# A change to a kernel

A Trainium2 kernel in Tile. Each change is traced through the code before it is run; then its result is given, and at the end why.

## The inputs

From the reference program:

~~~python
kernel_name = 'mk_seq_postln_d1_jaxref_r8_14a54f'
~~~

The reference program's inputs, by name, type and shape:

~~~text
L0_attn_hidden_states: float32 [2, 512, 512]
L0_attn_Wq: float32 [512, 4096]
L0_attn_Wk: float32 [512, 1024]
L0_attn_Wv: float32 [512, 1024]
L0_attn_Wo: float32 [4096, 512]
L0_ffn_W_base: float32 [512, 512]
L0_ffn_b_base: float32 [512]
L0_ffn_W_router: float32 [8, 512]
L0_ffn_b_router: float32 [8]
L0_ffn_lora_A: float32 [8, 512, 16]
L0_ffn_lora_B: float32 [8, 16, 512]
~~~

## The kernel

This version passes the check below.

~~~python
from contextlib import ExitStack, nullcontext
import concourse.bass as bass
import concourse.tile as tile
from concourse import mybir
from concourse.masks import make_identity
from concourse._compat import with_exitstack
F32 = mybir.dt.float32
F32R = mybir.dt.float32r
F16 = mybir.dt.float16
I32 = mybir.dt.int32
AF = mybir.ActivationFunctionType
ALU = mybir.AluOpType
AX = mybir.AxisListType
P = 128
NB, S, HID = 2, 512, 512
NT = S // P
KC = HID // P
NG = 8
HPG = 4
NE, NR = 8, 16
NRAW = 4
NW = 11
NQ = 6
SCALE = float(P) ** -0.5
NEG = -1.0e30
BIG = 3.0e38
EPS = 1e-5
@with_exitstack
def kernel_body(
    ctx: ExitStack,
    tc: tile.TileContext,
    x: bass.AP,
    wq: bass.AP,
    wk: bass.AP,
    wv: bass.AP,
    wo: bass.AP,
    w_base: bass.AP,
    b_base: bass.AP,
    w_router: bass.AP,
    b_router: bass.AP,
    lora_a: bass.AP,
    lora_b: bass.AP,
    out: bass.AP,
):
    nc = tc.nc
    const = ctx.enter_context(tc.tile_pool(name="const", bufs=1))
    sb = ctx.enter_context(tc.tile_pool(name="sb", bufs=1))
    ps = ctx.enter_context(tc.tile_pool(name="ps", bufs=1, space=bass.MemoryType.PSUM))
    x_rows = x.rearrange("b (t p) d -> (b t) p d", p=P)
    out_rows = out.rearrange("b (t p) d -> (b t) p d", p=P)
    warm = const.tile([P, S], mybir.dt.bfloat16, tag="warm", name="warm")
    nc.vector.memset(warm, 0.0)
    wps = ps.tile([P, S], F32, tag="PV", name="wps", bufs=1)
    for j in range(6):
        nc.tensor.matmul(wps, warm[:, :P], warm, start=True, stop=True)
    ident = const.tile([P, P], F32, tag="ident", name="ident")
    make_identity(nc, ident)
    mask = const.tile([P, S], F32, tag="mask", name="mask")
    nc.gpsimd.memset(mask, 0.0)
    nc.gpsimd.affine_select(
        out=mask[:, S - P : S], in_=mask[:, S - P : S], pattern=[[-1, P]],
        compare_op=ALU.is_ge, fill=NEG, base=0, channel_multiplier=1,
    )
    cmh = const.tile([P, 1], F32, tag="cmh", name="cmh")
    nc.gpsimd.memset(cmh, -0.5)
    xT = {}
    acc = {}
    def f(ap):
        return ap.bitcast(F32)
    hist = []
    def sync_load(dst, src):
        with tc.issue_after(hist[-2]) if len(hist) > 1 else nullcontext():
            return nc.sync.dma_start(dst, src)
    def sync_transpose(dst, src):
        hist.append(nc.sync.dma_start_transpose(dst, src).ins)
    def load_raw(src, name):
        raw = sb.tile([P, 512], F32, tag="raw", name=f"raw_{name}", bufs=NRAW)
        view = raw if len(src.shape) == 2 else raw.rearrange("p (a c) -> p a c", a=src.shape[1])
        sync_load(view, src)
        return view
    def split(hi, lo, view, fast=False):
        if fast:
            nc.scalar.copy(hi, view)
        else:
            nc.gpsimd.tensor_scalar(hi, view, 1.0, 1.0, ALU.mult, ALU.mult)
        (nc.vector if fast else nc.gpsimd).tensor_tensor(lo, view, f(hi), ALU.subtract)
    def load_split(hi, lo, src, name):
        split(hi, lo, load_raw(src, name))
    W = {}
    def weight(g, b, j, fast=False):
        name = f"w{g}_{b}_{j}"
        if j < 4:
            c0 = (g * HPG + j) * P
            src = wq[:, c0 : c0 + P]
        elif j < 6:
            src = (wk, wv)[j - 4][:, g * P : (g + 1) * P]
        else:
            r0 = (g * HPG + j - 6) * P
            src = wo[r0 : r0 + P, :]
        if j < 6:
            src = src.rearrange("(c p) d -> p c d", p=P)
        view = load_raw(src, name)
        def finish():
            shape = [P, 2, KC, P] if j < 6 else [P, 2, HID]
            w2 = sb.tile(shape, F32R, tag="w", name=name, bufs=NW)
            split(w2[:, 0], w2[:, 1], view, fast)
            W[(g, b, j)] = w2
        return finish
    def mm3(dst, pairs, first=True, last=True):
        n = len(pairs)
        for j, (a, b) in enumerate(pairs):
            nc.tensor.matmul(dst, a, b, start=first and j == 0, stop=last and j == n - 1)
    def split_psum(hl, psrc):
        nc.scalar.copy(hl[:, 0, :], psrc)
        nc.vector.tensor_tensor(hl[:, 1, :], psrc, f(hl[:, 0, :]), ALU.subtract)
    KT, QT, VT = {}, {}, {}
    def project(dst, g, b, j):
        w2, x2 = W.pop((g, b, j)), xT[b]
        pairs = []
        for c in range(KC):
            xh, xl = x2[:, 0, c, :], x2[:, 1, c, :]
            pairs += [(w2[:, 0, c, :], xh), (w2[:, 0, c, :], xl), (w2[:, 1, c, :], xh)]
        mm3(dst, pairs)
    def proj_k(g, b):
        pk = ps.tile([P, S], F32, tag="pj", name=f"pk{g}_{b}", bufs=2)
        project(pk, g, b, 4)
        k2 = sb.tile([P, 2, S], F32R, tag="K", name=f"k{g}_{b}", bufs=2)
        split_psum(k2, pk)
        kf = sb.tile([P, P], F32, tag="KF", name=f"kf{g}_{b}", bufs=2)
        nc.scalar.copy(kf, pk[:, :P])
        KT[(g, b)] = (k2, kf)
    def proj_q(g, b, h):
        pq = ps.tile([P, S], F32, tag="pj", name=f"pq{g}_{b}_{h}", bufs=2)
        project(pq, g, b, h)
        q2 = sb.tile([P, 2, S - P], F32R, tag="Q", name=f"q{g}_{b}_{h}", bufs=NQ)
        split_psum(q2, pq[:, P:])
        qf = sb.tile([P, P], F32, tag="QF", name=f"qf{g}_{b}_{h}", bufs=NQ)
        nc.scalar.copy(qf, pq[:, :P])
        QT[(g, b, h)] = (q2, qf)
    def proj_v(g, b):
        pv = ps.tile([P, S], F32, tag="pj", name=f"pvp{g}_{b}", bufs=2)
        project(pv, g, b, 5)
        st = sb.tile([P, 4], F32, tag="vst", name=f"vst{g}_{b}", bufs=3)
        nc.vector.tensor_reduce(st[:, 0:1], pv, AX.X, ALU.max, apply_absolute_value=True)
        nc.vector.tensor_scalar(
            st[:, 1:2].bitcast(I32), st[:, 0:1].bitcast(I32), 0x7F800000, None, ALU.bitwise_and
        )
        nc.vector.tensor_scalar(
            st[:, 2:3], st[:, 1:2], 2.0 ** -96, 2.0 ** -14, ALU.max, ALU.mult
        )
        nc.vector.reciprocal(st[:, 3:4], st[:, 2:3])
        nc.vector.tensor_scalar(st[:, 1:2], st[:, 2:3], 2.0 ** -15, None, ALU.mult)
        v2 = sb.tile([P, 2, S], F16, tag="V2", name=f"v2{g}_{b}")
        nc.scalar.activation(v2[:, 0, :], pv, AF.Copy, scale=st[:, 3:4])
        nc.vector.scalar_tensor_tensor(v2[:, 1, :], pv, st[:, 3:4], v2[:, 0, :], ALU.mult, ALU.subtract)
        vt = sb.tile([P, 2 * NT, P], F16, tag="VT", name=f"vt{g}_{b}", bufs=2)
        sync_transpose(vt, v2.rearrange("p a s -> p (a s)"))
        VT[(g, b)] = (vt, st)
    PT = {}
    def unit_a(g, b, i):
        n = P * (i + 1)
        k2, kf = KT[(g, b)]
        phl = sb.tile([P, 2, HPG, n], F16, tag="PHL", name=f"phl{g}_{b}_{i}", bufs=2)
        es = []
        st = sb.tile([P, 4, HPG], F32, tag="ast", name=f"ast{g}_{b}_{i}", bufs=3)
        for h in range(HPG):
            q2, qf = QT[(g, b, h)]
            sc = ps.tile([P, S], F32, tag="S", name=f"s{g}_{b}_{i}_{h}", bufs=4)
            if i == 0:
                mm3(sc[:, :n], [(qf, kf)])
            else:
                qs = slice((i - 1) * P, i * P)
                mm3(sc[:, :n], [
                    (q2[:, 0, qs], k2[:, 0, :n]),
                    (q2[:, 0, qs], k2[:, 1, :n]),
                    (q2[:, 1, qs], k2[:, 0, :n]),
                ])
            nc.vector.tensor_tensor_reduce(
                out=sc[:, :n], in0=sc[:, :n], in1=mask[:, S - n :], scale=-SCALE, scalar=BIG,
                op0=ALU.add, op1=ALU.min, accum_out=st[:, 0, h : h + 1],
            )
            nc.scalar.activation(
                sc[:, :n], sc[:, :n], AF.Exp, bias=st[:, 0, h : h + 1], scale=-1.0, accum_out=st[:, 1, h : h + 1]
            )
            es.append(sc)
            if h % 2 == 0:
                continue
            nc.vector.reciprocal(st[:, 2, h - 1 : h + 1], st[:, 1, h - 1 : h + 1])
            for j in (h - 1, h):
                r15 = st[:, 3, j : j + 1]
                nc.vector.tensor_scalar(r15, st[:, 2, j : j + 1], 32768.0, None, ALU.mult)
                nc.scalar.activation(phl[:, 0, j, :], es[j][:, :n], AF.Copy, scale=r15)
                nc.vector.scalar_tensor_tensor(
                    phl[:, 1, j, :], es[j][:, :n], r15, phl[:, 0, j, :], ALU.mult, ALU.subtract
                )
        pt = sb.tile([P, 2, HPG, i + 1, P], F16, tag="PT", name=f"pt{g}_{b}_{i}", bufs=2)
        sync_transpose(
            pt.rearrange("p a h t q -> p (a h t) q"), phl.rearrange("p a h n -> p (a h n)")
        )
        PT[(g, b, i)] = pt
    OT = {}
    def unit_b(g, b, i):
        vt, st = VT[(g, b)]
        pt = PT.pop((g, b, i))
        pv = ps.tile([P, HPG, P], F32, tag="PV", name=f"pv{g}_{b}_{i}")
        pairs = []
        for kt in range(i + 1):
            vh, vl = vt[:, kt, :], vt[:, NT + kt, :]
            pairs += [(vh, pt[:, 0, :, kt, :]), (vh, pt[:, 1, :, kt, :]), (vl, pt[:, 0, :, kt, :])]
        mm3(pv, pairs)
        o2 = sb.tile([P, 2, HPG, P], F32R, tag="O", name=f"o{g}_{b}_{i}", bufs=2)
        nc.scalar.activation(o2[:, 0], pv, AF.Copy, scale=st[:, 1:2])
        nc.vector.scalar_tensor_tensor(o2[:, 1], pv, st[:, 1:2], f(o2[:, 0]), ALU.mult, ALU.subtract)
        OT[(g, b, i)] = o2
    def unit_c(g, b, i):
        o2 = OT.pop((g, b, i))
        pw = ps.tile([P, HID], F32, tag="wo", name=f"pw{g}_{b}_{i}", bufs=1)
        pairs = []
        for h in range(HPG):
            w2 = W[(g, b, 6 + h)]
            pairs += [(o2[:, 0, h, :], w2[:, 0, :]), (o2[:, 0, h, :], w2[:, 1, :]), (o2[:, 1, h, :], w2[:, 0, :])]
        mm3(pw, pairs)
        a = acc[b * NT + i]
        nc.vector.tensor_tensor(a, a, pw, ALU.add)
    F = {}
    NL = NE * NR + NE
    def ffn_setup():
        base = [sb.tile([P, KC, HID], F32R, tag=f"base{q}", name=f"base{q}") for q in range(2)]
        lar = sb.tile([P, KC, NL], F32, tag="lar", name="lar")
        F["base"], F["lar"] = base, lar
        for ob in range(4):
            raw = sb.tile([P, 512], F32, tag="acc", name=f"rawb{ob}", bufs=8)
            sync_load(raw, w_base[ob * P : (ob + 1) * P, :])
            pt = ps.tile([P, KC, P], F32, tag="pj", name=f"wbt{ob}", bufs=2)
            for c in range(KC):
                nc.tensor.transpose(pt[:, c, :], raw[:, c * P : (c + 1) * P], ident)
            hi, lo = (base[q][:, :, ob * P : (ob + 1) * P] for q in range(2))
            nc.scalar.copy(hi, pt)
            nc.vector.tensor_tensor(lo, pt, f(hi), ALU.subtract)
        raw = sb.tile([P, 512], F32, tag="xf", name="rawr")
        sync_load(raw[:NE, :], w_router)
        pt = ps.tile([P, KC, NE], F32, tag="pj", name="wrt", bufs=2)
        for c in range(KC):
            nc.tensor.transpose(pt[:, c, :], raw[:NE, c * P : (c + 1) * P], ident[:NE, :NE])
        nc.scalar.copy(lar[:, :, NE * NR :], pt)
        for c in range(KC):
            sync_load(
                lar[:, c, : NE * NR].rearrange("p (e r) -> p e r", e=NE),
                lora_a[:, c * P : (c + 1) * P, :].rearrange("e p r -> p e r"),
            )
        lb = sb.tile([P, 2, HID], F32R, tag="lorab", name="lorab")
        load_split(lb[:, 0, :], lb[:, 1, :], lora_b.rearrange("e r o -> (e r) o"), "lorab")
        F["lb"] = lb
        bias = sb.tile([P, HID + NE], F32, tag="ffnbias", name="ffnbias")
        sync_load(bias[:, :HID], b_base.rearrange("(o n) -> o n", o=1).broadcast_to([P, HID]))
        sync_load(bias[:, HID:], b_router.rearrange("(o n) -> o n", o=1).broadcast_to([P, NE]))
        F["bias"] = bias
        kk = sb.tile([P, NE], F32, tag="karr", name="karr")
        for e in range(NE):
            nc.gpsimd.memset(kk[:, e : e + 1], float(e + 1))
        F["k"] = kk
    def behind(engine):
        return tc.issue_after(next(i for i in reversed(nc.cur_bb.bb.instructions) if i.engine == engine))
    def layernorm(dst, src, name, tail):
        st = sb.tile([P, 12], F32, tag="lnst", name=f"ln{name}", bufs=2)
        nc.vector.bn_stats(st[:, 0:6], src)
        nc.vector.bn_aggr(st[:, 6:8], st[:, 0:6])
        nc.vector.tensor_scalar(st[:, 9:10], st[:, 7:8], EPS, None, ALU.add)
        with tc.high_priority():
            nc.gpsimd.tensor_tensor(st[:, 8:9], st[:, 9:10], cmh, ALU.pow)
        yield
        with nullcontext() if tail else behind(mybir.EngineType.DVE):
            nc.vector.tensor_scalar(dst, src, st[:, 6:7], st[:, 8:9], ALU.subtract, ALU.mult)
    def ffn(t, tail):
        base, lar, lb, bias, kk = F["base"], F["lar"], F["lb"], F["bias"], F["k"]
        a = acc[t]
        yield from layernorm(a, a, f"a{t}", tail)
        px = ps.tile([P, KC, P], F32, tag="S" if tail else "wo", name=f"px{t}", bufs=4 if tail else 1)
        for c in range(KC):
            nc.tensor.transpose(px[:, c, :], a[:, c * P : (c + 1) * P], ident)
        xf = sb.tile([P, KC, P], F32, tag="xf", name=f"xf{t}")
        x2 = sb.tile([P, 2, KC, P], F32R, tag="x2", name=f"x2{t}")
        nc.scalar.copy(xf, px)
        nc.scalar.copy(x2[:, 0], px)
        nc.vector.tensor_tensor(x2[:, 1], px, f(x2[:, 0]), ALU.subtract)
        nc.gpsimd.tensor_tensor(a, a, bias[:, :HID], ALU.add)
        yield
        pb = ps.tile([P, NL], F32, tag="S" if tail else "pj", name=f"pb{t}", bufs=4 if tail else 2)
        mm3(pb, [(xf[:, c, :], lar[:, c, :]) for c in range(KC)])
        def base_part():
            pa = ps.tile([P, HID], F32, tag="pj", name=f"pa{t}", bufs=2)
            pairs = []
            for c in range(KC):
                xh, xl = x2[:, 0, c, :], x2[:, 1, c, :]
                pairs += [(xh, base[0][:, c, :]), (xh, base[1][:, c, :]), (xl, base[0][:, c, :])]
            mm3(pa, pairs, last=False)
            return pa
        if tail:
            pa = base_part()
        r = sb.tile([P, 6, NE], F32, tag="rt", name=f"rt{t}", bufs=2)
        s = sb.tile([P, 4], F32, tag="rs", name=f"rs{t}", bufs=2)
        z, zs, zc, sup, tmp, w = (r[:, j, :] for j in range(6))
        nc.vector.tensor_tensor(z, pb[:, NE * NR :], bias[:, HID:], ALU.add)
        nc.vector.max(zs, z)
        nc.vector.tensor_tensor_scan(zc, zs, zs, 0.0, ALU.add, ALU.bypass)
        nc.vector.tensor_tensor(tmp, zs, kk, ALU.mult)
        nc.vector.scalar_tensor_tensor(sup, tmp, 1.0, zc, ALU.add, ALU.is_gt, accum_out=s[:, 0:1])
        nc.vector.scalar_tensor_tensor(tmp, kk, s[:, 0:1], zc, ALU.is_equal, ALU.mult, accum_out=s[:, 1:2])
        nc.vector.reciprocal(s[:, 3:4], s[:, 0:1])
        nc.vector.tensor_scalar(s[:, 2:3], s[:, 1:2], -1.0, s[:, 3:4], ALU.add, ALU.mult)
        nc.vector.tensor_scalar(w, z, s[:, 2:3], 0.0, ALU.subtract, ALU.max)
        hw = sb.tile([P, NE, NR], F32, tag="hw", name=f"hw{t}")
        nc.vector.tensor_tensor(
            hw, pb[:, : NE * NR].rearrange("p (e r) -> p e r", e=NE),
            w.unsqueeze(2).broadcast_to([P, NE, NR]), ALU.mult,
        )
        yield
        ph = ps.tile([P, P], F32, tag="S" if tail else "wo", name=f"phw{t}", bufs=4 if tail else 1)
        nc.tensor.transpose(ph, hw.rearrange("p e r -> p (e r)"), ident)
        h2 = sb.tile([P, 2, P], F32R, tag="h2", name=f"h2{t}")
        split_psum(h2, ph)
        yield
        if not tail:
            pa = base_part()
        mm3(pa, [(h2[:, 0, :], lb[:, 0, :]), (h2[:, 0, :], lb[:, 1, :]), (h2[:, 1, :], lb[:, 0, :])], first=False)
        nc.vector.tensor_tensor(a, a, pa, ALU.add)
        y = sb.tile([P, HID], F32, tag="E", name=f"y{t}", bufs=4)
        yield from layernorm(y, a, f"b{t}", tail)
        nc.sync.dma_start(out_rows[t], y)
        yield
    live = []
    def step_ffn(one=False):
        for gen in live[:1] if one else live[::-1]:
            if next(gen, "end") == "end":
                live.remove(gen)
    def transpose_x(b, t):
        px = ps.tile([P, KC, P], F32, tag=("PV", "pj")[t % 2] if b else "S", name=f"xt{b}_{t}", bufs=1 + t % 2 if b else 4)
        for c in range(KC):
            nc.tensor.transpose(px[:, c, :], acc[b * NT + t][:, c * P : (c + 1) * P], ident)
        hi, lo = (xT[b][:, q, :, t * P : (t + 1) * P] for q in range(2))
        return (
            nc.scalar.copy(hi, px).ins,
            nc.vector.tensor_tensor(lo, px, f(hi), ALU.subtract).ins,
        )
    def load_x(b):
        for t in range(b * NT, b * NT + NT):
            acc[t] = sb.tile([P, HID], F32, tag="acc", name=f"acc{t}", bufs=8)
            if b == 0 and t % 2:
                nc.scalar.dma_start(acc[t], x_rows[t])
            else:
                sync_load(acc[t], x_rows[t])
        xT[b] = sb.tile([P, 2, KC, S], F32R, tag="xT", name=f"xT{b}")
    groups = [(g, b) for b in range(NB) for g in range(NG)]
    units = [(g, b, i if (g, b) != groups[-1] else NT - 1 - i) for g, b in groups for i in range(NT)]
    load_x(0)
    first = [weight(0, 0, 4)]
    first += [weight(0, 0, j, fast=True) for j in (0, 1)]
    first[0]()
    for t in range(NT):
        hi, lo = transpose_x(0, t)
    proj_k(0, 0)
    for j in (2, 3, 5):
        first.append(weight(0, 0, j, fast=True))
    with tc.issue_after(hi), tc.issue_after(lo):
        for h in range(HPG):
            first[1 + h]()
            proj_q(0, 0, h)
        first[5]()
        proj_v(0, 0)
    for j in (6, 7, 8, 9, 4, 0, 1, 5, 2, 3):
        weight(*(groups[0] if j > 5 else groups[1]), j)()
    queue = []
    def advance(new=None):
        while queue:
            queue.pop(0)()
        if new:
            queue.append(weight(*new))
    LB, LC = 1, 2
    for s in range(len(units) + LC):
        if s < len(units):
            g, b, i = units[s]
            k = b * NG + g + 1
            nx = groups[k] if k < len(groups) else None
            n2 = groups[k + 1] if k + 1 < len(groups) else None
            if s == NT * (NG - 1):
                load_x(1)
            unit_a(g, b, i)
            if (g, b) == groups[-1]:
                step_ffn()
            if nx:
                if i == 0 and nx == (0, 1):
                    for t in range(NT):
                        transpose_x(1, t)
                for n, j in (((0, 4), (1, 0)), ((2, 1),), ((3, 5),), ((4, 2), (5, 3)))[i]:
                    if j == 4:
                        proj_k(*nx)
                    elif j == 5:
                        proj_v(*nx)
                    else:
                        proj_q(*nx, j)
                    if n2:
                        advance((*n2, j))
                    else:
                        advance((*nx, 6 + n) if n < HPG else None)
            if s == NT * (NG - 3):
                ffn_setup()
        if s >= LB and s - LB < len(units):
            unit_b(*units[s - LB])
            step_ffn((g, b) != groups[-1])
        if s >= LC:
            n = s - LC
            u = units[n]
            k = u[1] * NG + u[0] + 1
            if u[:2] != groups[-1] and u[:2] != (0, 0) and n % NT == 0:
                for fin in wo_next:
                    fin()
            unit_c(*u)
            if (g, b) == groups[-1]:
                step_ffn()
            if n % NT == NT - 1 and k + 1 < len(groups):
                wo_next = [weight(*groups[k], 6 + h) for h in range(HPG)]
            if u[0] == NG - 1:
                live.append(ffn(u[1] * NT + u[2], u[1] == NB - 1))
    while live:
        step_ffn()
_INS = [
    "L0_attn_hidden_states", "L0_attn_Wq", "L0_attn_Wk", "L0_attn_Wv", "L0_attn_Wo",
    "L0_ffn_W_base", "L0_ffn_b_base", "L0_ffn_W_router", "L0_ffn_b_router",
    "L0_ffn_lora_A", "L0_ffn_lora_B",
]
_OUTS = [((2, 512, 512), "float32")]
def kernel(**inputs):
    import numpy as _np
    import concourse.bacc as _bacc
    import concourse.tile as _tile
    from concourse import mybir as _mybir
    from concourse.bass_utils import run_bass_kernel_spmd as _run
    nc = _bacc.Bacc("TRN2", target_bir_lowering=False, num_devices=1)
    arrays, args = {}, []
    for name in _INS:
        a = _np.ascontiguousarray(inputs[name])
        arrays[f"in_{name}_dram"] = a
        args.append(nc.dram_tensor(f"in_{name}_dram", a.shape, _mybir.dt.from_np(a.dtype), kind="ExternalInput").ap())
    for i, (shape, dtype) in enumerate(_OUTS):
        dt = _mybir.dt.from_np(_np.dtype(dtype))
        args.append(nc.dram_tensor(f"out_{i}_dram", shape, dt, kind="ExternalOutput").ap())
    with _tile.TileContext(nc) as tc:
        kernel_body(tc, *args)
    r = _run(nc, [arrays], core_ids=[0])
    got = tuple(r.results[0][f"out_{i}_dram"] for i in range(len(_OUTS)))
    return got[0]
~~~

## The check

Each version is built for the chip and then run in the instruction-level simulator with its race detector on. The run must end, and the outputs must be finite and agree with the reference within bounds. A version can fail by a data race, a semaphore race, a deadlock, NaN or inf, wrong values, a read of memory that it has not written, or a refusal by the build. The simulator fills memory that was never written with NaN and refuses most reads of bytes that still belong to an earlier tile. Tile gives a tile its slot at its first write; tiles of one tag take their slots in the order in which the code first writes them, while other ready work may be reordered; a deadlock over slots is found when the kernel is built.

## Change 1, to the kernel above

~~~diff
--- before.py
+++ after.py
@@ -8,6 +8,7 @@
 F32R = mybir.dt.float32r
 F16 = mybir.dt.float16
 I32 = mybir.dt.int32
+BF16 = mybir.dt.bfloat16
 AF = mybir.ActivationFunctionType
 ALU = mybir.AluOpType
 AX = mybir.AxisListType
@@ -18,27 +19,28 @@
 NG = 8
 HPG = 4
 NE, NR = 8, 16
-NRAW = 4
-NW = 11
+NL = NE * NR + NE
+NRAW = 10
 NQ = 6
 SCALE = float(P) ** -0.5
 NEG = -1.0e30
 BIG = 3.0e38
 EPS = 1e-5
+TOP = 14
+CUT = 2.0**-24
 @with_exitstack
 def kernel_body(
     ctx: ExitStack,
     tc: tile.TileContext,
     x: bass.AP,
+    xt: bass.AP,
     wq: bass.AP,
     wk: bass.AP,
     wv: bass.AP,
     wo: bass.AP,
     w_base: bass.AP,
-    b_base: bass.AP,
-    w_router: bass.AP,
-    b_router: bass.AP,
-    lora_a: bass.AP,
+    lar_in: bass.AP,
+    bias_in: bass.AP,
     lora_b: bass.AP,
     out: bass.AP,
 ):
@@ -48,7 +50,7 @@
     ps = ctx.enter_context(tc.tile_pool(name="ps", bufs=1, space=bass.MemoryType.PSUM))
     x_rows = x.rearrange("b (t p) d -> (b t) p d", p=P)
     out_rows = out.rearrange("b (t p) d -> (b t) p d", p=P)
-    warm = const.tile([P, S], mybir.dt.bfloat16, tag="warm", name="warm")
+    warm = const.tile([P, S], BF16, tag="warm", name="warm")
     nc.vector.memset(warm, 0.0)
     wps = ps.tile([P, S], F32, tag="PV", name="wps", bufs=1)
     for j in range(6):
@@ -63,7 +65,8 @@
     )
     cmh = const.tile([P, 1], F32, tag="cmh", name="cmh")
     nc.gpsimd.memset(cmh, -0.5)
-    xT = {}
+    ones = const.tile([8, P], F32, tag="ones", name="ones")
+    nc.gpsimd.memset(ones, 1.0)
     acc = {}
     def f(ap):
         return ap.bitcast(F32)
@@ -75,108 +78,163 @@
         hist.append(nc.sync.dma_start_transpose(dst, src).ins)
     def load_raw(src, name):
         raw = sb.tile([P, 512], F32, tag="raw", name=f"raw_{name}", bufs=NRAW)
-        view = raw if len(src.shape) == 2 else raw.rearrange("p (a c) -> p a c", a=src.shape[1])
-        sync_load(view, src)
-        return view
-    def split(hi, lo, view, fast=False):
+        sync_load(raw, src if len(src.shape) == 2 else src.rearrange("p a c -> p (a c)"))
+        return raw
+    def split(hi, lo, view):
+        nc.gpsimd.tensor_scalar(hi, view, 1.0, 1.0, ALU.mult, ALU.mult)
+        nc.gpsimd.tensor_tensor(lo, view, f(hi), ALU.subtract)
+    def split16(hi, lo, view, by, fast=False):
         if fast:
-            nc.scalar.copy(hi, view)
+            nc.scalar.activation(hi, view, AF.Copy, scale=by)
+            nc.vector.scalar_tensor_tensor(lo, view, by, hi, ALU.mult, ALU.subtract)
         else:
+            nc.gpsimd.tensor_scalar(view, view, by, 1.0, ALU.mult, ALU.mult)
             nc.gpsimd.tensor_scalar(hi, view, 1.0, 1.0, ALU.mult, ALU.mult)
-        (nc.vector if fast else nc.gpsimd).tensor_tensor(lo, view, f(hi), ALU.subtract)
-    def load_split(hi, lo, src, name):
-        split(hi, lo, load_raw(src, name))
-    W = {}
-    def weight(g, b, j, fast=False):
-        name = f"w{g}_{b}_{j}"
+            nc.gpsimd.tensor_tensor(lo, view, hi, ALU.subtract)
+    def amax(dst, view):
+        nc.vector.tensor_reduce(dst, view, AX.X, ALU.max, apply_absolute_value=True)
+    def scales(mx, n, name):
+        pt = ps.tile([P, P], F32, tag="pj", name=f"mt{name}", bufs=2)
+        nc.tensor.transpose(pt[:n, :], mx, ident)
+        e = sb.tile([8, 2], F32, tag="sce", name=f"sce{name}", bufs=2)
+        nc.vector.tensor_reduce(e[:n, 0:1], pt[:n, :], AX.X, ALU.max)
+        nc.vector.tensor_scalar(
+            e[:n, 1:2].bitcast(I32), e[:n, 0:1].bitcast(I32), 0x7F800000, None, ALU.bitwise_and
+        )
+        nc.vector.tensor_scalar(e[:n, 0:1], e[:n, 1:2], 2.0**-96, 2.0**-TOP, ALU.max, ALU.mult)
+        dg = sb.tile([8, 8], F32, tag="scd", name=f"scd{name}", bufs=2)
+        nc.vector.tensor_scalar(dg[:n, :n], ident[:n, :n], e[:n, 0:1], None, ALU.mult)
+        pb = ps.tile([P, 8], F32, tag="pj", name=f"mb{name}", bufs=2)
+        nc.tensor.matmul(pb[:, :n], ones[:n, :], dg[:n, :n], start=True, stop=True)
+        sc = sb.tile([P, 2, 8], F32, tag="sc", name=f"sc{name}", bufs=8)
+        nc.vector.tensor_copy(sc[:, 0, :n], pb[:, :n])
+        nc.vector.reciprocal(sc[:, 1, :n], pb[:, :n])
+        return sc
+    W, SC = {}, {}
+    def source(g, j):
         if j < 4:
-            c0 = (g * HPG + j) * P
-            src = wq[:, c0 : c0 + P]
-        elif j < 6:
-            src = (wk, wv)[j - 4][:, g * P : (g + 1) * P]
+            return wq[g * HPG + j]
+        if j < 6:
+            return (wk, wv)[j - 4][g]
+        r0 = (g * HPG + j - 6) * P
+        return wo[r0 : r0 + P, :]
+    def w_tile(g, j):
+        shape = [P, 2, KC, P] if j < 6 else [P, 2, HID]
+        tag, bufs = ("w", 12) if j < 6 else ("wo", 8)
+        W[(g, j)] = sb.tile(shape, F16, tag=tag, name=f"w{g}_{j}", bufs=bufs)
+        return [W[(g, j)][:, q].rearrange("p a c -> p (a c)") if j < 6 else W[(g, j)][:, q] for q in range(2)]
+    def prepare(g, js, fast=False):
+        raws = [load_raw(source(g, j), f"{g}_{j}") for j in js]
+        yield
+        name = f"{g}_{js[0]}"
+        mx = sb.tile([P, 8], F32, tag="mx", name=f"mx{name}", bufs=2)
+        for k, raw in enumerate(raws):
+            amax(mx[:, k : k + 1], raw)
+        n = len(js)
+        if js[0] >= 6:
+            amax(mx[:, n : n + 1], mx[:, :n])
+            sc = scales(mx[:, n : n + 1], 1, name)
         else:
-            r0 = (g * HPG + j - 6) * P
-            src = wo[r0 : r0 + P, :]
-        if j < 6:
-            src = src.rearrange("(c p) d -> p c d", p=P)
-        view = load_raw(src, name)
-        def finish():
-            shape = [P, 2, KC, P] if j < 6 else [P, 2, HID]
-            w2 = sb.tile(shape, F32R, tag="w", name=name, bufs=NW)
-            split(w2[:, 0], w2[:, 1], view, fast)
-            W[(g, b, j)] = w2
-        return finish
+            sc = scales(mx[:, :n], n, name)
+        for k, j in enumerate(js):
+            SC[(g, j)] = [sc[:, q, (0 if j >= 6 else k) : (0 if j >= 6 else k) + 1] for q in range(2)]
+        yield
+        for k, j in enumerate(js):
+            split16(*w_tile(g, j), raws[k], SC[(g, j)][1], fast)
+            if k % 2:
+                yield
+    def run(gen):
+        for _ in gen:
+            pass
+    xT, XS = {}, {}
+    def load_xT(b):
+        raw = sb.tile([P, KC, S], F32, tag="xraw", name=f"xraw{b}")
+        for c in range(KC):
+            if b == 0 and c % 2:
+                nc.scalar.dma_start(raw[:, c, :], xt[b, :, c, :])
+            else:
+                sync_load(raw[:, c, :], xt[b, :, c, :])
+        return raw
+    def split_xT(b, raw):
+        mx = sb.tile([P, 8], F32, tag="mx", name=f"mxx{b}", bufs=2)
+        for c in range(KC):
+            amax(mx[:, c : c + 1], raw[:, c, :])
+        amax(mx[:, 4:5], mx[:, :4])
+        sc = scales(mx[:, 4:5], 1, f"x{b}")
+        XS[b] = [sb.tile([P, 2], F32, tag=f"xs{b}", name=f"xs{b}")[:, q : q + 1] for q in range(2)]
+        for q in range(2):
+            nc.vector.tensor_copy(XS[b][q], sc[:, q, 0:1])
+        xT[b] = sb.tile([P, 2, KC, S], F16, tag=f"xT{b}", name=f"xT{b}")
+        for c in range(KC):
+            split16(xT[b][:, 0, c, :], xT[b][:, 1, c, :], raw[:, c, :], XS[b][1], b == 0)
+    def load_x(b):
+        for t in range(b * NT, b * NT + NT):
+            acc[t] = sb.tile([P, HID], F32, tag="acc", name=f"acc{t}", bufs=8)
+            sync_load(acc[t], x_rows[t])
     def mm3(dst, pairs, first=True, last=True):
         n = len(pairs)
         for j, (a, b) in enumerate(pairs):
             nc.tensor.matmul(dst, a, b, start=first and j == 0, stop=last and j == n - 1)
-    def split_psum(hl, psrc):
-        nc.scalar.copy(hl[:, 0, :], psrc)
-        nc.vector.tensor_tensor(hl[:, 1, :], psrc, f(hl[:, 0, :]), ALU.subtract)
-    KT, QT, VT = {}, {}, {}
+    def cut_psum(hi, lo, psrc, by):
+        nc.scalar.activation(hi, psrc, AF.Copy, scale=by)
+        nc.vector.scalar_tensor_tensor(lo, psrc, by, hi, ALU.mult, ALU.subtract)
+    KT, QT, VT, LM = {}, {}, {}, {}
     def project(dst, g, b, j):
-        w2, x2 = W.pop((g, b, j)), xT[b]
+        w2, x2 = W[(g, j)], xT[b]
         pairs = []
         for c in range(KC):
             xh, xl = x2[:, 0, c, :], x2[:, 1, c, :]
             pairs += [(w2[:, 0, c, :], xh), (w2[:, 0, c, :], xl), (w2[:, 1, c, :], xh)]
         mm3(dst, pairs)
+    def factors(g, b):
+        lm = sb.tile([P, 8], F32, tag="lm", name=f"lm{g}_{b}", bufs=3)
+        tx = XS[b][0]
+        nc.vector.tensor_scalar(lm[:, 4:5], SC[(g, 4)][0], tx, None, ALU.mult)
+        for h in range(HPG):
+            nc.vector.tensor_scalar(lm[:, 5:6], SC[(g, h)][0], tx, lm[:, 4:5], ALU.mult, ALU.mult)
+            nc.vector.tensor_scalar(
+                lm[:, h : h + 1], lm[:, 5:6], -SCALE * 2.0**48, -(2.0**-80), ALU.mult, ALU.min
+            )
+        LM[(g, b)] = lm
     def proj_k(g, b):
         pk = ps.tile([P, S], F32, tag="pj", name=f"pk{g}_{b}", bufs=2)
         project(pk, g, b, 4)
-        k2 = sb.tile([P, 2, S], F32R, tag="K", name=f"k{g}_{b}", bufs=2)
-        split_psum(k2, pk)
-        kf = sb.tile([P, P], F32, tag="KF", name=f"kf{g}_{b}", bufs=2)
-        nc.scalar.copy(kf, pk[:, :P])
-        KT[(g, b)] = (k2, kf)
+        k2 = sb.tile([P, 2, S], F16, tag="K", name=f"k{g}_{b}", bufs=2)
+        cut_psum(k2[:, 0, :], k2[:, 1, :], pk, CUT)
+        KT[(g, b)] = k2
     def proj_q(g, b, h):
         pq = ps.tile([P, S], F32, tag="pj", name=f"pq{g}_{b}_{h}", bufs=2)
         project(pq, g, b, h)
-        q2 = sb.tile([P, 2, S - P], F32R, tag="Q", name=f"q{g}_{b}_{h}", bufs=NQ)
-        split_psum(q2, pq[:, P:])
-        qf = sb.tile([P, P], F32, tag="QF", name=f"qf{g}_{b}_{h}", bufs=NQ)
-        nc.scalar.copy(qf, pq[:, :P])
-        QT[(g, b, h)] = (q2, qf)
+        q2 = sb.tile([P, 2, S], F16, tag="Q", name=f"q{g}_{b}_{h}", bufs=NQ)
+        cut_psum(q2[:, 0, :], q2[:, 1, :], pq, CUT)
+        QT[(g, b, h)] = q2
     def proj_v(g, b):
         pv = ps.tile([P, S], F32, tag="pj", name=f"pvp{g}_{b}", bufs=2)
         project(pv, g, b, 5)
-        st = sb.tile([P, 4], F32, tag="vst", name=f"vst{g}_{b}", bufs=3)
-        nc.vector.tensor_reduce(st[:, 0:1], pv, AX.X, ALU.max, apply_absolute_value=True)
-        nc.vector.tensor_scalar(
-            st[:, 1:2].bitcast(I32), st[:, 0:1].bitcast(I32), 0x7F800000, None, ALU.bitwise_and
-        )
-        nc.vector.tensor_scalar(
-            st[:, 2:3], st[:, 1:2], 2.0 ** -96, 2.0 ** -14, ALU.max, ALU.mult
-        )
-        nc.vector.reciprocal(st[:, 3:4], st[:, 2:3])
-        nc.vector.tensor_scalar(st[:, 1:2], st[:, 2:3], 2.0 ** -15, None, ALU.mult)
         v2 = sb.tile([P, 2, S], F16, tag="V2", name=f"v2{g}_{b}")
-        nc.scalar.activation(v2[:, 0, :], pv, AF.Copy, scale=st[:, 3:4])
-        nc.vector.scalar_tensor_tensor(v2[:, 1, :], pv, st[:, 3:4], v2[:, 0, :], ALU.mult, ALU.subtract)
+        cut_psum(v2[:, 0, :], v2[:, 1, :], pv, CUT)
         vt = sb.tile([P, 2 * NT, P], F16, tag="VT", name=f"vt{g}_{b}", bufs=2)
         sync_transpose(vt, v2.rearrange("p a s -> p (a s)"))
-        VT[(g, b)] = (vt, st)
+        VT[(g, b)] = vt
+        factors(g, b)
     PT = {}
     def unit_a(g, b, i):
         n = P * (i + 1)
-        k2, kf = KT[(g, b)]
+        k2, lm = KT[(g, b)], LM[(g, b)]
         phl = sb.tile([P, 2, HPG, n], F16, tag="PHL", name=f"phl{g}_{b}_{i}", bufs=2)
         es = []
         st = sb.tile([P, 4, HPG], F32, tag="ast", name=f"ast{g}_{b}_{i}", bufs=3)
         for h in range(HPG):
-            q2, qf = QT[(g, b, h)]
+            q2 = QT[(g, b, h)]
             sc = ps.tile([P, S], F32, tag="S", name=f"s{g}_{b}_{i}_{h}", bufs=4)
-            if i == 0:
-                mm3(sc[:, :n], [(qf, kf)])
-            else:
-                qs = slice((i - 1) * P, i * P)
-                mm3(sc[:, :n], [
-                    (q2[:, 0, qs], k2[:, 0, :n]),
-                    (q2[:, 0, qs], k2[:, 1, :n]),
-                    (q2[:, 1, qs], k2[:, 0, :n]),
-                ])
+            qs = slice(i * P, (i + 1) * P)
+            mm3(sc[:, :n], [
+                (q2[:, 0, qs], k2[:, 0, :n]),
+                (q2[:, 0, qs], k2[:, 1, :n]),
+                (q2[:, 1, qs], k2[:, 0, :n]),
+            ])
             nc.vector.tensor_tensor_reduce(
-                out=sc[:, :n], in0=sc[:, :n], in1=mask[:, S - n :], scale=-SCALE, scalar=BIG,
+                out=sc[:, :n], in0=sc[:, :n], in1=mask[:, S - n :], scale=lm[:, h : h + 1], scalar=BIG,
                 op0=ALU.add, op1=ALU.min, accum_out=st[:, 0, h : h + 1],
             )
             nc.scalar.activation(
@@ -189,10 +247,7 @@
             for j in (h - 1, h):
                 r15 = st[:, 3, j : j + 1]
                 nc.vector.tensor_scalar(r15, st[:, 2, j : j + 1], 32768.0, None, ALU.mult)
-                nc.scalar.activation(phl[:, 0, j, :], es[j][:, :n], AF.Copy, scale=r15)
-                nc.vector.scalar_tensor_tensor(
-                    phl[:, 1, j, :], es[j][:, :n], r15, phl[:, 0, j, :], ALU.mult, ALU.subtract
-                )
+                cut_psum(phl[:, 0, j, :], phl[:, 1, j, :], es[j][:, :n], r15)
         pt = sb.tile([P, 2, HPG, i + 1, P], F16, tag="PT", name=f"pt{g}_{b}_{i}", bufs=2)
         sync_transpose(
             pt.rearrange("p a h t q -> p (a h t) q"), phl.rearrange("p a h n -> p (a h n)")
@@ -200,7 +255,7 @@
         PT[(g, b, i)] = pt
     OT = {}
     def unit_b(g, b, i):
-        vt, st = VT[(g, b)]
+        vt = VT[(g, b)]
         pt = PT.pop((g, b, i))
         pv = ps.tile([P, HPG, P], F32, tag="PV", name=f"pv{g}_{b}_{i}")
         pairs = []
@@ -208,52 +263,39 @@
             vh, vl = vt[:, kt, :], vt[:, NT + kt, :]
             pairs += [(vh, pt[:, 0, :, kt, :]), (vh, pt[:, 1, :, kt, :]), (vl, pt[:, 0, :, kt, :])]
         mm3(pv, pairs)
-        o2 = sb.tile([P, 2, HPG, P], F32R, tag="O", name=f"o{g}_{b}_{i}", bufs=2)
-        nc.scalar.activation(o2[:, 0], pv, AF.Copy, scale=st[:, 1:2])
-        nc.vector.scalar_tensor_tensor(o2[:, 1], pv, st[:, 1:2], f(o2[:, 0]), ALU.mult, ALU.subtract)
+        o2 = sb.tile([P, 2, HPG, P], F16, tag="O", name=f"o{g}_{b}_{i}", bufs=2)
+        cut_psum(o2[:, 0], o2[:, 1], pv, 2.0**-15)
         OT[(g, b, i)] = o2
-    def unit_c(g, b, i):
+    def out_factor(g, b):
+        lm = LM[(g, b)]
+        nc.vector.tensor_scalar(lm[:, 6:7], SC[(g, 5)][0], XS[b][0], SC[(g, 6)][0], ALU.mult, ALU.mult)
+        nc.vector.tensor_scalar(lm[:, 7:8], lm[:, 6:7], 2.0**24, None, ALU.mult)
+    def unit_c(g, b, i, first):
         o2 = OT.pop((g, b, i))
+        if first:
+            out_factor(g, b)
         pw = ps.tile([P, HID], F32, tag="wo", name=f"pw{g}_{b}_{i}", bufs=1)
         pairs = []
         for h in range(HPG):
-            w2 = W[(g, b, 6 + h)]
+            w2 = W[(g, 6 + h)]
             pairs += [(o2[:, 0, h, :], w2[:, 0, :]), (o2[:, 0, h, :], w2[:, 1, :]), (o2[:, 1, h, :], w2[:, 0, :])]
         mm3(pw, pairs)
         a = acc[b * NT + i]
-        nc.vector.tensor_tensor(a, a, pw, ALU.add)
+        nc.vector.scalar_tensor_tensor(a, pw, LM[(g, b)][:, 7:8], a, ALU.mult, ALU.add)
     F = {}
-    NL = NE * NR + NE
     def ffn_setup():
         base = [sb.tile([P, KC, HID], F32R, tag=f"base{q}", name=f"base{q}") for q in range(2)]
+        for c in range(KC):
+            split(base[0][:, c, :], base[1][:, c, :], load_raw(w_base[:, c, :], f"base{c}"))
+            yield
         lar = sb.tile([P, KC, NL], F32, tag="lar", name="lar")
+        sync_load(lar, lar_in)
         F["base"], F["lar"] = base, lar
-        for ob in range(4):
-            raw = sb.tile([P, 512], F32, tag="acc", name=f"rawb{ob}", bufs=8)
-            sync_load(raw, w_base[ob * P : (ob + 1) * P, :])
-            pt = ps.tile([P, KC, P], F32, tag="pj", name=f"wbt{ob}", bufs=2)
-            for c in range(KC):
-                nc.tensor.transpose(pt[:, c, :], raw[:, c * P : (c + 1) * P], ident)
-            hi, lo = (base[q][:, :, ob * P : (ob + 1) * P] for q in range(2))
-            nc.scalar.copy(hi, pt)
-            nc.vector.tensor_tensor(lo, pt, f(hi), ALU.subtract)
-        raw = sb.tile([P, 512], F32, tag="xf", name="rawr")
-        sync_load(raw[:NE, :], w_router)
-        pt = ps.tile([P, KC, NE], F32, tag="pj", name="wrt", bufs=2)
-        for c in range(KC):
-            nc.tensor.transpose(pt[:, c, :], raw[:NE, c * P : (c + 1) * P], ident[:NE, :NE])
-        nc.scalar.copy(lar[:, :, NE * NR :], pt)
-        for c in range(KC):
-            sync_load(
-                lar[:, c, : NE * NR].rearrange("p (e r) -> p e r", e=NE),
-                lora_a[:, c * P : (c + 1) * P, :].rearrange("e p r -> p e r"),
-            )
         lb = sb.tile([P, 2, HID], F32R, tag="lorab", name="lorab")
-        load_split(lb[:, 0, :], lb[:, 1, :], lora_b.rearrange("e r o -> (e r) o"), "lorab")
+        split(lb[:, 0, :], lb[:, 1, :], load_raw(lora_b, "lorab"))
         F["lb"] = lb
         bias = sb.tile([P, HID + NE], F32, tag="ffnbias", name="ffnbias")
-        sync_load(bias[:, :HID], b_base.rearrange("(o n) -> o n", o=1).broadcast_to([P, HID]))
-        sync_load(bias[:, HID:], b_router.rearrange("(o n) -> o n", o=1).broadcast_to([P, NE]))
+        sync_load(bias, bias_in.broadcast_to([P, HID + NE]))
         F["bias"] = bias
         kk = sb.tile([P, NE], F32, tag="karr", name="karr")
         for e in range(NE):
@@ -318,13 +360,14 @@
         ph = ps.tile([P, P], F32, tag="S" if tail else "wo", name=f"phw{t}", bufs=4 if tail else 1)
         nc.tensor.transpose(ph, hw.rearrange("p e r -> p (e r)"), ident)
         h2 = sb.tile([P, 2, P], F32R, tag="h2", name=f"h2{t}")
-        split_psum(h2, ph)
+        nc.scalar.copy(h2[:, 0, :], ph)
+        nc.vector.tensor_tensor(h2[:, 1, :], ph, f(h2[:, 0, :]), ALU.subtract)
         yield
         if not tail:
             pa = base_part()
         mm3(pa, [(h2[:, 0, :], lb[:, 0, :]), (h2[:, 0, :], lb[:, 1, :]), (h2[:, 1, :], lb[:, 0, :])], first=False)
         nc.vector.tensor_tensor(a, a, pa, ALU.add)
-        y = sb.tile([P, HID], F32, tag="E", name=f"y{t}", bufs=4)
+        y = sb.tile([P, HID], F32, tag="y", name=f"y{t}", bufs=2)
         yield from layernorm(y, a, f"b{t}", tail)
         nc.sync.dma_start(out_rows[t], y)
         yield
@@ -333,102 +376,97 @@
         for gen in live[:1] if one else live[::-1]:
             if next(gen, "end") == "end":
                 live.remove(gen)
-    def transpose_x(b, t):
-        px = ps.tile([P, KC, P], F32, tag=("PV", "pj")[t % 2] if b else "S", name=f"xt{b}_{t}", bufs=1 + t % 2 if b else 4)
-        for c in range(KC):
-            nc.tensor.transpose(px[:, c, :], acc[b * NT + t][:, c * P : (c + 1) * P], ident)
-        hi, lo = (xT[b][:, q, :, t * P : (t + 1) * P] for q in range(2))
-        return (
-            nc.scalar.copy(hi, px).ins,
-            nc.vector.tensor_tensor(lo, px, f(hi), ALU.subtract).ins,
-        )
-    def load_x(b):
-        for t in range(b * NT, b * NT + NT):
-            acc[t] = sb.tile([P, HID], F32, tag="acc", name=f"acc{t}", bufs=8)
-            if b == 0 and t % 2:
-                nc.scalar.dma_start(acc[t], x_rows[t])
-            else:
-                sync_load(acc[t], x_rows[t])
-        xT[b] = sb.tile([P, 2, KC, S], F32R, tag="xT", name=f"xT{b}")
-    groups = [(g, b) for b in range(NB) for g in range(NG)]
+    groups = [(g, b) for g in range(NG - 2) for b in range(NB)]
+    groups += [(g, b) for b in range(NB) for g in (NG - 2, NG - 1)]
+    starts = {g: groups.index((g, 0)) for g in range(NG)}
     units = [(g, b, i if (g, b) != groups[-1] else NT - 1 - i) for g, b in groups for i in range(NT)]
+    raw0 = load_xT(0)
+    first = [prepare(0, js, True) for js in ((4, 0), (1, 2, 3, 5))]
+    next(first[0])
+    next(first[1])
+    split_xT(0, raw0)
+    run(first[0])
+    proj_k(0, 0)
+    proj_q(0, 0, 0)
+    run(first[1])
+    for h in (1, 2, 3):
+        proj_q(0, 0, h)
+    proj_v(0, 0)
     load_x(0)
-    first = [weight(0, 0, 4)]
-    first += [weight(0, 0, j, fast=True) for j in (0, 1)]
-    first[0]()
-    for t in range(NT):
-        hi, lo = transpose_x(0, t)
-    proj_k(0, 0)
-    for j in (2, 3, 5):
-        first.append(weight(0, 0, j, fast=True))
-    with tc.issue_after(hi), tc.issue_after(lo):
-        for h in range(HPG):
-            first[1 + h]()
-            proj_q(0, 0, h)
-        first[5]()
-        proj_v(0, 0)
-    for j in (6, 7, 8, 9, 4, 0, 1, 5, 2, 3):
-        weight(*(groups[0] if j > 5 else groups[1]), j)()
-    queue = []
-    def advance(new=None):
-        while queue:
-            queue.pop(0)()
-        if new:
-            queue.append(weight(*new))
+    run(prepare(0, (6, 7, 8, 9)))
+    raw1 = load_xT(1)
+    split_xT(1, raw1)
+    load_x(1)
+    jobs = []
+    def advance():
+        for gen in jobs[:1]:
+            if next(gen, "end") == "end":
+                jobs.remove(gen)
     LB, LC = 1, 2
     for s in range(len(units) + LC):
         if s < len(units):
             g, b, i = units[s]
-            k = b * NG + g + 1
-            nx = groups[k] if k < len(groups) else None
-            n2 = groups[k + 1] if k + 1 < len(groups) else None
-            if s == NT * (NG - 1):
-                load_x(1)
+            k = s // NT
+            nx = groups[k + 1] if k + 1 < len(groups) else None
+            if i == 0 and (g, b) != groups[-1]:
+                for g2 in range(1, NG):
+                    if starts[g2] == k + 2:
+                        jobs.append(prepare(g2, (4, 0, 1, 5, 2, 3)))
+                    if starts[g2] == k + 1:
+                        jobs.append(prepare(g2, (6, 7, 8, 9)))
+                if k == 8:
+                    jobs.append(ffn_setup())
+            advance()
             unit_a(g, b, i)
             if (g, b) == groups[-1]:
                 step_ffn()
             if nx:
-                if i == 0 and nx == (0, 1):
-                    for t in range(NT):
-                        transpose_x(1, t)
-                for n, j in (((0, 4), (1, 0)), ((2, 1),), ((3, 5),), ((4, 2), (5, 3)))[i]:
+                for j in ((4, 0), (1,), (5,), (2, 3))[i]:
                     if j == 4:
                         proj_k(*nx)
                     elif j == 5:
                         proj_v(*nx)
                     else:
                         proj_q(*nx, j)
-                    if n2:
-                        advance((*n2, j))
-                    else:
-                        advance((*nx, 6 + n) if n < HPG else None)
-            if s == NT * (NG - 3):
-                ffn_setup()
+                    advance()
         if s >= LB and s - LB < len(units):
             unit_b(*units[s - LB])
             step_ffn((g, b) != groups[-1])
+            advance()
         if s >= LC:
             n = s - LC
             u = units[n]
-            k = u[1] * NG + u[0] + 1
-            if u[:2] != groups[-1] and u[:2] != (0, 0) and n % NT == 0:
-                for fin in wo_next:
-                    fin()
-            unit_c(*u)
+            unit_c(*u, n % NT == 0)
+            advance()
             if (g, b) == groups[-1]:
                 step_ffn()
-            if n % NT == NT - 1 and k + 1 < len(groups):
-                wo_next = [weight(*groups[k], 6 + h) for h in range(HPG)]
             if u[0] == NG - 1:
                 live.append(ffn(u[1] * NT + u[2], u[1] == NB - 1))
     while live:
         step_ffn()
-_INS = [
-    "L0_attn_hidden_states", "L0_attn_Wq", "L0_attn_Wk", "L0_attn_Wv", "L0_attn_Wo",
-    "L0_ffn_W_base", "L0_ffn_b_base", "L0_ffn_W_router", "L0_ffn_b_router",
-    "L0_ffn_lora_A", "L0_ffn_lora_B",
-]
 _OUTS = [((2, 512, 512), "float32")]
+def _layout(inputs):
+    import numpy as np
+    a = {k.split("_", 2)[2]: np.asarray(v) for k, v in inputs.items()}
+    def blocks(w):
+        return w.reshape(KC, P, -1, P).transpose(2, 1, 0, 3)
+    def rows(w):
+        return w.reshape(KC, P, -1).transpose(1, 0, 2)
+    x = a["hidden_states"]
+    lar = np.concatenate([a["lora_A"].transpose(1, 0, 2).reshape(HID, NE * NR), a["W_router"].T], axis=1)
+    out = {
+        "x": x,
+        "xt": x.transpose(0, 2, 1).reshape(NB, KC, P, S).transpose(0, 2, 1, 3),
+        "wq": blocks(a["Wq"]),
+        "wk": blocks(a["Wk"]),
+        "wv": blocks(a["Wv"]),
+        "wo": a["Wo"],
+        "base": rows(a["W_base"].T),
+        "lar": rows(lar),
+        "bias": np.concatenate([a["b_base"], a["b_router"]])[None, :],
+        "lora_b": a["lora_B"].reshape(NE * NR, HID),
+    }
+    return {k: np.ascontiguousarray(v) for k, v in out.items()}
 def kernel(**inputs):
     import numpy as _np
     import concourse.bacc as _bacc
@@ -437,8 +475,7 @@
     from concourse.bass_utils import run_bass_kernel_spmd as _run
     nc = _bacc.Bacc("TRN2", target_bir_lowering=False, num_devices=1)
     arrays, args = {}, []
-    for name in _INS:
-        a = _np.ascontiguousarray(inputs[name])
+    for name, a in _layout(inputs).items():
         arrays[f"in_{name}_dram"] = a
         args.append(nc.dram_tensor(f"in_{name}_dram", a.shape, _mybir.dt.from_np(a.dtype), kind="ExternalInput").ap())
     for i, (shape, dtype) in enumerate(_OUTS):
~~~

### Trace

1. The diff in order:
 - Constants: `NRAW` 4 to 10, `NW` gone, `TOP`, `CUT`, `BF16`, global `NL`.
 - Signature: `xt`, `lar_in`, `bias_in` replace device-side transposes and separate biases.
 - `ones` [8,P] const.
 - `load_raw`/`split`/`split16`: F32 raw tiles, F16 hi/lo pairs.
 - `amax`, `scales`: tags `pj` (PSUM), `sce`, `scd`, `sc` (bufs 8).
 - `source`, `w_tile`, `prepare`: tags `w` (12), `wo` (8), `mx` (2); weights keyed (g,j).
 - `load_xT`, `split_xT`: tags `xraw`, `xs{b}`, `xT{b}`.
 - `cut_psum`, `factors`, the projections, `unit_a/b/c`: F16 operands, tag `lm` (3).
 - `ffn_setup` becomes a generator; `y` tag; `h2` split inlined.
 - Driver: new group order, `jobs`; host `_layout`.

2. Host layout shapes. `blocks(Wq)` gives [32,128,4,128], so `wq[g*HPG+j]` is [128,4,128] and its flattened form is [128,512], matching `raw`. `wk[g]` has the same shape. `xt` is [2,128,4,512], and `xt[b,:,c,:]` fills `raw[:, c, :]`. `lar` is rows of [512,136], giving [128,4,136], equal to the tile. `bias` is [1,520]. The ten dictionary entries follow the signature order x, xt, wq, wk, wv, wo, w_base, lar_in, bias_in, lora_b. These agree.

3. PSUM. Tags are `PV` 1, `pj` 2, `S` 4, `wo` 1: eight banks. `scales` takes `pt` and then `pb` from `pj`; `pt` is read once before `pb`, and `pb` is read by a copy and a reciprocal. Neither is held longer, so two slots suffice.

4. `scales` operands. `transpose(pt[:n,:], mx, ident)` has mx [128,n], output [n,128]. The reduce yields [n,1]; `dg` is diag(e); `ones[:n,:].T @ dg` puts e_k in column k on all 128 partitions. `ones` is written by its memset. The vector instructions take at most one tensor from PSUM. GpSimd touches only SBUF in `split16`.

5. SBUF bytes per partition. raw 20480, w 24576, wo 16384, xraw 8192, xT0 and xT1 16384, acc 16384, K 4096, Q 12288, V2 2048, VT 4096, PHL 16384, PT 16384, O 4096, base 16384, lar 2176, lorab 4096, bias 2080, xf 2048, x2 4096, h2 1024, y 4096, hw 512. That is 198304. Constants add about 4.1 KiB and the small statistics about 2 KiB, so roughly 204.5 thousand bytes against about 212,800. It fits by more than 5 KiB.

6. Raw slots at start. `prepare(0,(4,0))` takes two and `prepare(0,(1,2,3,5))` four, six of ten. The next four `wo` loads take the remainder. `mx` order of first write is mxx0, mx0_4, mx0_1; each is finished after its transpose. No cycle there.

7. Does `split_xT` own both of its scale cells? The lines are
 `XS[b] = [sb.tile([P, 2], F32, tag=f"xs{b}", name=f"xs{b}")[:, q : q + 1] for q in range(2)]`.
 The `sb.tile` call stands inside the comprehension, so it runs once per q. For b=0 it makes two tiles: T0, of which column 0 is kept, and T1, of which column 1 is kept. Both have tag `xs0`. The call gives no `bufs`, and the pool is `tile_pool(name="sb", bufs=1)`. One slot serves two tiles.

8. Who writes them, and when? `nc.vector.tensor_copy(XS[b][q], sc[:, q, 0:1])` writes T0 at q=0, which takes the slot. At q=1 it writes T1, which needs the same slot. T1 can take it only after T0 is released, and the release depends on every accessor of T0, later ones included.

9. Who reads T0? `factors(g, b)` has `tx = XS[b][0]`, read for every g from 0 to 7 with b=0. `out_factor(g, b)` reads `XS[b][0]` too, the last time for g=7 in group (7,0). So T0 is live for nearly all of batch 0.

10. Can those reads run without T1? T1 is the `by` of `split16(..., raw[:, c, :], XS[b][1], b == 0)`, which writes `xT[0]`. `project` reads `xT[0]`, so `proj_k(0,0)`, `proj_q` and all scores wait on T1. `factors(0,0)` itself needs only SC and T0. However `lm` has `bufs=3`: the fourth `lm` tile needs the first one released, and the first is read as `scale=lm[:, h : h + 1]` in `unit_a(0,0,i)`. That instruction reads `sc` made from K and Q of group (0,0), which come from `xT[0]`.

11. The cycle closes: copy to T1 waits for release of T0; release of T0 waits for `factors`/`out_factor` of later groups; these write `lm` tiles whose slots wait for `unit_a(0,0,·)`; that waits for `proj_k(0,0)`, for `xT[0]`, for `split16`, for the copy to T1. In addition, `out_factor(0,0)` writes the same `lm` tile that `unit_a(0,0,·)` reads, a write after read: even the first group alone closes the cycle.

12. Could reordering break it? First writes within a tag keep code order, so T1 cannot go ahead of T0. The read-after-write edges above are data edges. No schedule avoids the cycle. For comparison, `base{q}` gives each q its own tag, which `xs{b}` does not.

13. Remaining places. `tensor_tensor_reduce` now takes a [P,1] AP as `scale`; whether its builder accepts this is not printed, and the Trainium skill's pointer-scalar description in the scalar-operands page allows [P,1] operands for the Vector engine in general. `sc` with 8 bufs covers x0, x1 and a few groups. `w` with 12 slots holds two g, and pairs free as a g finishes its last projection. The factor scale `-SCALE*2^48` matches two `CUT` of 2^-24, and `2^24` in `out_factor` undoes V's cut, the 2^15 already being undone by `2.0**-15`. Values look consistent, though they are never reached.

14. Weighing: the slot cycle on `xs0` is certain on every schedule and is met while the kernel is being built, before any simulated data. The only rival is a refusal of the AP scale, which no printed line supports. The forecast is a deadlock over the single `xs0` slot.

Verdict before the run: it deadlocks (chance of passing: 4 in 100).

### Result

The version deadlocked.

~~~text
DeadlockException: Deadlock detected!
Tile xs0_124 (needed by I-126, InstTensorCopy from kernel.py::166) is waiting for a slot of tag 'xs0' (without tag= or offset=, a tile's tag is its name) of pool 'sb' (bufs=1); all of that tag's slots are held by xs0_123.
Tile xraw1_347 (needed by I-348, InstDMACopy from kernel.py::76) is waiting for a slot of tag 'xraw' of pool 'sb' (bufs=1); all of that tag's slots are held by xraw0_87.
Tile raw_1_1_400 (needed by I-401, InstDMACopy from kernel.py::76) is waiting for a slot of tag 'raw' of pool 'sb' (bufs=10); all of that tag's slots are held by raw_0_1_96, raw_0_2_98, raw_0_3_100, raw_0_5_102, raw_0_6_304, raw_0_7_306, raw_0_8_308, raw_0_9_310, raw_1_0_398, raw_1_4_396.
If the tiles on a line above must be live at the same time, raise bufs= for their tag or give some of them another tag.
  line 484, in kernel: with _tile.TileContext(nc) as tc:
~~~

## Trying a fix

Steps 7 to 11 found it: `xs0_124`, needed by I-126, waits for `xs0_123`; the `xraw` and `raw` lines are its backlog. One tile must hold both columns. Likely hidden: lockstep batch-0 `ffn` generators cycle over `x2`, `wo` and `pj`; they must finish singly first.

~~~diff
--- before.py
+++ after.py
@@ -162,5 +162,6 @@
         amax(mx[:, 4:5], mx[:, :4])
         sc = scales(mx[:, 4:5], 1, f"x{b}")
-        XS[b] = [sb.tile([P, 2], F32, tag=f"xs{b}", name=f"xs{b}")[:, q : q + 1] for q in range(2)]
+        xs = sb.tile([P, 2], F32, tag=f"xs{b}", name=f"xs{b}")
+        XS[b] = [xs[:, q : q + 1] for q in range(2)]
         for q in range(2):
             nc.vector.tensor_copy(XS[b][q], sc[:, q, 0:1])
@@ -417,4 +418,7 @@
                 if k == 8:
                     jobs.append(ffn_setup())
+            if (g, b) == groups[-1] and i == NT - 1:
+                while live:
+                    step_ffn(True)
             advance()
             unit_a(g, b, i)
~~~

One `xs` tile per batch needs one slot, and its two column writes no longer wait on each other. At s = 60 the four batch-0 generators finish one by one, so no `x2` tile waits for a `pa` ordered behind a later generator's `pb`. The tail generators then start alone at s = 62, as before. No space is added. Remaining risks are the unseen numerical bounds and the [P, 1] `scale`; a pass is likely. Chance of passing: 80 in 100.

The patched version passed the check.

The run confirms that the build now ends and the outputs agree; the patched version was not run on a chip. The single `xs` tile cures the slot fault and keeps the whole change. The drain of `live` was not tested alone, so its need is not proven. It gives up interleaving the batch-0 `ffn` parts with the units of the last group; more steps per unit during groups (7, 0) and (6, 1) would be another place. "start alone at s = 62": the first tail generator is only appended there, and first stepped at s = 63.

## Why change 1 failed

One slot cannot serve two tiles of one tag when the first one's release depends on the second one's first write. That follows from Tile's rule that a slot is given at the first write and freed after the last accessor.

Before the change V's scales could not be caught in this way. Each call of `proj_v` made one statistics tile with tag `vst` and took both of V's scales from its columns.

On a chip. The build stops while the instructions are being ordered, so no program exists and nothing reaches a chip.

The trace in hindsight. The forecast was right. Steps 7 to 9 decided it, together with the chain in step 10 from T1 through `xT[0]` to the projections.

Step 10, "`factors(0,0)` itself needs only SC and T0", is misleading as a sign of readiness. Its SC for heads 1 to 3 comes from `scales` for `(1, 2, 3, 5)`, whose `pj` tiles are first written after `pk0_0` and `pq0_0_0`, and those need `xT[0]`. That reader is already stuck.

Step 11 is false in "`out_factor(0,0)` writes the same `lm` tile that `unit_a(0,0,·)` reads, a write after read". The writes go to columns 6 and 7, while the reads take columns 0 to 3. The ring closes without it.

The patched version keeps the [P,1] `scale` that step 13 left open, so the build accepts it. Step 14 calls that refusal "The only rival". The trace did not follow the `ffn` generators of batch 0 into the last group; whether they would have deadlocked there was not run by itself.

To carry over. When a change calls `pool.tile()` inside a comprehension or loop, count the tiles made per tag against `bufs`, and where they exceed it, follow every access of the tile that holds the slot to see whether any depends on the first write of the tile that is to take it.
